# Rework of the token-side tail: routing batch sizes, layout of the turned tokens, and the order of late moment, statistics and weight-split work on three engines

A Trainium2 kernel in raw Bass, reviewed for correctness before it was run.

## The reference

~~~python
import numpy as np
import jax
import jax.numpy as jnp
def _softmax(x, axis=-1):
    return jax.nn.softmax(x, axis=axis)
def _gelu(x):
    return jax.nn.gelu(x, approximate=True)
def _silu(x):
    return jax.nn.silu(x)
def _sigmoid(x):
    return jax.nn.sigmoid(x)
def _layernorm(x, axis=-1, eps=1e-05):
    m = jnp.mean(x, axis=axis, keepdims=True)
    v = jnp.var(x, axis=axis, keepdims=True)
    return (x - m) / jnp.sqrt(v + eps)
def _scatter_add(tgt, idx, src, axis=0):
    return tgt.at[idx].add(src)
def _segment_sum(src, seg, n):
    return jax.ops.segment_sum(src, seg, n)
kernel_name = 'mk_metaformer_d1_conv_nchw2048_r4_f9501d'
def setup_inputs(seed: int=0):
    np.random.seed(seed)
    _w = jnp.asarray
    def _rec_inputs():
        import jax
        import jax.numpy as jnp
        _gk = jax.random.key(seed)
        x = -0.0003929 + 0.9999 * jax.random.normal(jax.random.fold_in(_gk, 1), (4, 512, 16, 32), jnp.float32)
        return x
    x = _rec_inputs()
    def _L0_conv_setup():
        import jax, jax.numpy as jnp
        import numpy as np
        B, L, H, D = (4, 512, 16, 32)
        KERNEL_SIZES = (3, 7, 15)
        C = H * D
        def _causal_dwconv(x_flat, w):
            k = w.shape[-1]
            return jax.lax.conv_general_dilated(x_flat, w, window_strides=(1,), padding=[(k - 1, 0)], dimension_numbers=('NCH', 'OIH', 'NCH'), feature_group_count=x_flat.shape[1])
        key = jax.random.key(seed)
        k0, k1, k2, k3, k4 = jax.random.split(key, 5)
        x = jax.random.normal(k0, (B, L, H, D), dtype=jnp.float32)
        w3 = jax.random.normal(k1, (C, 1, 3), dtype=jnp.float32) * 0.02
        w7 = jax.random.normal(k2, (C, 1, 7), dtype=jnp.float32) * 0.02
        w15 = jax.random.normal(k3, (C, 1, 15), dtype=jnp.float32) * 0.02
        bound = 1.0 / np.sqrt(3 * D)
        w_mix = jax.random.uniform(k4, (D, 3 * D), dtype=jnp.float32, minval=-bound, maxval=bound)
        return {'x': x, 'w3': w3, 'w7': w7, 'w15': w15, 'w_mix': w_mix}
    _L0_conv_all = _L0_conv_setup()
    _L0_conv_in = {k: v for k, v in _L0_conv_all.items() if k in ('w3', 'w7', 'w15', 'w_mix')}
    del _L0_conv_all
    def _L0_ffn_setup():
        import jax, jax.numpy as jnp
        import numpy as np
        NUM_EXPERTS = 8
        TOP_K = 2
        FFN_DIM = 512
        HIDDEN_DIM = 1024
        key = jax.random.key(seed)
        k0, k1, k2, k3, k4 = jax.random.split(key, 5)
        scale = 0.02
        return {'hidden_states': jax.random.normal(k0, (2, 256, FFN_DIM), dtype=jnp.float32), 'gate_w': jax.random.normal(k1, (NUM_EXPERTS, FFN_DIM), dtype=jnp.float32) * scale, 'w1': jax.random.normal(k2, (NUM_EXPERTS, FFN_DIM, HIDDEN_DIM), dtype=jnp.float32) * scale, 'w2': jax.random.normal(k3, (NUM_EXPERTS, HIDDEN_DIM, FFN_DIM), dtype=jnp.float32) * scale, 'w3': jax.random.normal(k4, (NUM_EXPERTS, FFN_DIM, HIDDEN_DIM), dtype=jnp.float32) * scale}
    _L0_ffn_all = _L0_ffn_setup()
    _L0_ffn_in = {k: v for k, v in _L0_ffn_all.items() if k in ('gate_w', 'w1', 'w2', 'w3')}
    del _L0_ffn_all
    return {'x': x, 'L0_conv_w3': _L0_conv_in['w3'], 'L0_conv_w7': _L0_conv_in['w7'], 'L0_conv_w15': _L0_conv_in['w15'], 'L0_conv_w_mix': _L0_conv_in['w_mix'], 'L0_ffn_gate_w': _L0_ffn_in['gate_w'], 'L0_ffn_w1': _L0_ffn_in['w1'], 'L0_ffn_w2': _L0_ffn_in['w2'], 'L0_ffn_w3': _L0_ffn_in['w3']}
def reference(x, L0_conv_w3, L0_conv_w7, L0_conv_w15, L0_conv_w_mix, L0_ffn_gate_w, L0_ffn_w1, L0_ffn_w2, L0_ffn_w3):
    import jax
    import jax.numpy as jnp
    def _L0_conv_ref(x, w3, w7, w15, w_mix):
        import jax, jax.numpy as jnp
        import numpy as np
        B, L, H, D = (4, 512, 16, 32)
        KERNEL_SIZES = (3, 7, 15)
        C = H * D
        def _causal_dwconv(x_flat, w):
            k = w.shape[-1]
            return jax.lax.conv_general_dilated(x_flat, w, window_strides=(1,), padding=[(k - 1, 0)], dimension_numbers=('NCH', 'OIH', 'NCH'), feature_group_count=x_flat.shape[1])
        b, l, h, d = x.shape
        n_scales = 3
        x_flat = x.reshape(b, l, h * d).transpose(0, 2, 1)
        outs = [_causal_dwconv(x_flat, w) for w in (w3, w7, w15)]
        y = jnp.concatenate(outs, axis=1)
        y = y.reshape(b, h, n_scales * d, l).transpose(0, 3, 1, 2)
        return jnp.einsum('blhm,dm->blhd', y, w_mix)
    def _L0_ffn_ref(hidden_states, gate_w, w1, w2, w3):
        import jax, jax.numpy as jnp
        import numpy as np
        NUM_EXPERTS = 8
        TOP_K = 2
        FFN_DIM = 512
        HIDDEN_DIM = 1024
        origin_shape = hidden_states.shape
        x = hidden_states.reshape(-1, FFN_DIM)
        n_tokens = x.shape[0]
        router_logits = x @ gate_w.T
        routing_probs = jax.nn.softmax(router_logits.astype(jnp.float32), axis=-1)
        topk_w, topk_idx = jax.lax.top_k(routing_probs, TOP_K)
        topk_w = topk_w / jnp.sum(topk_w, axis=-1, keepdims=True)
        topk_w = topk_w.astype(x.dtype)
        token_ids = jnp.arange(n_tokens)[:, None]
        full_w = jnp.zeros((n_tokens, NUM_EXPERTS), dtype=x.dtype)
        full_w = full_w.at[token_ids, topk_idx].add(topk_w)
        h = jax.nn.silu(jnp.einsum('nf,efh->enh', x, w1)) * jnp.einsum('nf,efh->enh', x, w3)
        y = jnp.einsum('enh,ehf->enf', h, w2)
        out = jnp.einsum('enf,ne->nf', y, full_w)
        return out.reshape(origin_shape)
    def _gn(v, G=32, eps=1e-05):
        B_, C_, H_, W_ = v.shape
        g = v.reshape(B_, G, C_ // G, H_, W_)
        m = jnp.mean(g, axis=(2, 3, 4), keepdims=True)
        s = jnp.var(g, axis=(2, 3, 4), keepdims=True)
        return ((g - m) / jnp.sqrt(s + eps)).reshape(v.shape)
    def _ln_c(v, eps=1e-06):
        m = jnp.mean(v, axis=1, keepdims=True)
        s = jnp.var(v, axis=1, keepdims=True)
        return (v - m) / jnp.sqrt(s + eps)
    def _ln_t(v, eps=1e-05):
        m = jnp.mean(v, axis=-1, keepdims=True)
        s = jnp.var(v, axis=-1, keepdims=True)
        return (v - m) / jnp.sqrt(s + eps)
    def _to_tokens(v):
        B_, C_, H_, W_ = v.shape
        return v.reshape(B_, C_, H_ * W_).transpose(0, 2, 1)
    def _from_tokens(t, like):
        B_, C_, H_, W_ = like.shape
        return t.transpose(0, 2, 1).reshape(B_, C_, H_, W_)
    x = x + _L0_conv_ref(_ln_c(x), L0_conv_w3, L0_conv_w7, L0_conv_w15, L0_conv_w_mix)
    t = _to_tokens(x)
    t = t + _L0_ffn_ref(_ln_t(t), L0_ffn_gate_w, L0_ffn_w1, L0_ffn_w2, L0_ffn_w3)
    x = _from_tokens(t, x)
    return x
_drawn_inputs = setup_inputs
def setup_inputs(seed=0):
    import zlib
    import numpy as np
    out = dict(_drawn_inputs(seed))
    spreads = {}
    factors = {'L0_conv_w3': 4.47, 'L0_conv_w7': 3.127}
    for name, (base, spread) in spreads.items():
        noise = np.random.default_rng([zlib.crc32(name.encode()), seed]).standard_normal(out[name].shape)
        drawn = base * np.exp(spread * noise) if base else spread * noise
        out[name] = jnp.asarray(drawn.astype(out[name].dtype))
    for name, factor in factors.items():
        out[name] = (out[name] * factor).astype(out[name].dtype)
    return out
~~~

## The kernel before

This version passed the check below.

Parts that the change does not touch are left out, as marked.

~~~python
from contextlib import ExitStack
import concourse.bass as bass
from concourse import mybir
F32 = mybir.dt.float32
F32R = mybir.dt.float32r
I32 = mybir.dt.int32
ALU = mybir.AluOpType
ACT = mybir.ActivationFunctionType
AX_X = mybir.AxisListType.X
P = 128
NB = 4
L = 512
NQ = L // P
D = 32
NBLK = 16
TAPS = (3, 7, 15)
NS = len(TAPS)
LAGS = tuple(NQ * -(-(k + NQ - 1) // NQ) for k in TAPS)
TAP_AT = tuple(NBLK * sum(LAGS[n + 1:]) for n in range(NS))
PAD = max(LAGS) // NQ - 1
WB = 3
WC = 2 * LAGS[1] * D + LAGS[2] * D
XB = 4
NT = NBLK
E = 8
TILES = NT * 2 + E - 1
SLOT_TILES = 2 * -(-(TILES + 2) // 2)
UNITS = 6
TOKENS = NT * P
EPS_C = 1e-6
EPS_T = 1e-5
LONG = 5
STEPS = NS * LONG + NBLK - LONG
ORDER = (0, 1, 5, 2, 6, 3, 7, 4) + tuple(range(8, NT))
BATCHES = ((0, 8), (8, 12), (12, NT))
KB = 1024
RAW = (0, 8 * KB)
W_AT = 16 * KB
XT_AT = W_AT + 128 * KB
F_AT = XT_AT + 32 * KB
K_AT = F_AT + 16 * KB
HI_SLOT = (0, 1, 2, 3, 4, 14)
LO_SLOT = (5, 6, 7, 8, 13, 15)
RAW_SLOT = (9, 10, 11, 12)
HALO = NB * (PAD + P) * 4
def last_step(p):
    return NS * p + NS - 1 if p < LONG else p + 2 * LONG
def post_step(n):
    p = ORDER[n]
    return NS * LONG + p if p < LONG else last_step(p) + 1
def posts(t):
    return [n for n in range(NT) if post_step(n) == t]
def ended(t):
    return [p for p in range(NBLK) if last_step(p) == t]
def parts(t):
    if t < NS * LONG:
        order, head = (2 - t % NS,), NBLK - 1 - t // NS
    else:
        order, head = range(NS), NBLK - 1 - (t - 2 * LONG)
    return [(*divmod(NS * head + j, NBLK), j) for j in order]
def moment_bank(n):
    return 7 if n < BATCHES[0][1] and n % 2 else 4
def logit_bank(n):
    return 6 if BATCHES[1][0] <= n < BATCHES[1][1] else 5
def columns(t):
    return sum(LAGS[n] * D for n, _, _ in parts(t))
def metaformer(nc, xt, taps_d, mix_d, gate_d, units, out):
    with ExitStack() as ctx:
        def at(name, byte, shape, dt=F32):
            with ExitStack() as s:
                if byte:
                    s.enter_context(nc.sbuf_tensor(f"under_{name}", [P, byte // 4], F32))
                return s.enter_context(nc.sbuf_tensor(name, shape, dt))
        def sem(name):
            return ctx.enter_context(nc.semaphore(name))
        xn_dram = nc.dram_tensor("xn_rows", [TOKENS, L], F32, kind="Internal").ap()
        rows_of = [out[P * n:P * n + P, :].rearrange("(b d) (q i) -> (d q) b i", b=NB, q=NQ) for n in range(NT)]
        xn_of = [xn_dram[P * n:P * n + P, :].rearrange("(b d) (q i) -> (d q) b i", b=NB, q=NQ) for n in range(NT)]
        xs_hi = at("xs_hi", W_AT, [P, NBLK, NB, PAD + P], F32R)
        xs_lo = at("xs_lo", W_AT + 40 * KB, [P, NBLK, NB, PAD + P], F32R)
        small_at = W_AT + NBLK * HALO
        taps = at("taps", small_at, [P, NBLK * sum(LAGS)])
        mixT = at("mixT", small_at + 2560, [P, NS, D])
        xs = [at(f"xs{n}", small_at + 2944 + 2 * KB * n, [P, NB, P]) for n in range(2)]
        wc_at = W_AT + 40 * KB + NBLK * HALO
        wc = [at(f"wc{n}", wc_at + 4 * WC * n, [P, WC]) for n in range(WB)]
        wc_hi = [at(f"wc_hi{n}", wc_at + 4 * WC * (WB + n), [P, WC], F32R) for n in range(WB)]
        wc_lo = [at(f"wc_lo{n}", wc_at + 4 * WC * (2 * WB + n), [P, WC], F32R) for n in range(WB)]
        xnT = [at(f"xnT{n}", wc_at + 12 * WC * WB + 2 * KB * n, [P, NQ, P]) for n in range(2)]
        w_raw = ([at(f"w_raw{k}", RAW[k], [P, 4, 512]) for k in range(2)]
                 + [at(f"w_raw{2 + k}", W_AT + 8 * KB * s, [P, 4, 512]) for k, s in enumerate(RAW_SLOT)])
# ... lines 92 to 94 left out
        XT = [at(f"XT{r}", XT_AT + 2 * KB * r, [P, NB, P]) for r in range(NBLK)]
# ... lines 96 to 104 left out
        h = at("h", F_AT + 12 * KB, [P, 2, 512])
        xnb = [at(f"xnb{n}", F_AT + 2 * KB * n, [P, NB, P]) for n in range(XB)]
        h_at = F_AT + 12 * KB
        over = at("over", h_at, [P, E, 16])
# ... lines 109 to 114 left out
        def keep(name, shape, dt=F32):
# ... lines 116 to 120 left out
            return t
        ident, below, ones, iota, sumq = (keep(n, [P, P]) for n in ("ident", "below", "ones", "iota", "sumq"))
        maskq = keep("maskq", [P, NQ])
        eps = keep("eps", [P, 2])
# ... lines 125 to 155 left out
        gate_lo = keep("gate_lo", [P, 2 * NT])
        bn6 = [keep(f"bn6_{n}", [P, NB, 6]) for n in range(4)]
        spread = [keep(f"spread{n}", [P, NB, NQ, 6]) for n in range(4)]
        mv = [keep(f"mv{n}", [P, NB, 2]) for n in range(6)]
        rs = [keep(f"rs{n}", [P, NB]) for n in range(6)]
        nb = [keep(f"nb{n}", [P, NB]) for n in range(6)]
        B = [ctx.enter_context(nc.psum_tensor(f"bank{n}", [P, 512], F32)) for n in range(8)]
        x_in = [sem(f"x_in{r}") for r in range(NBLK)]
# ... lines 164 to 170 left out
        wc_ready, wc_hi_out, wc_lo_out = sem("wc_ready"), sem("wc_hi_out"), sem("wc_lo_out")
        step_ps, resid = sem("step_ps"), sem("resid")
        t_spread, t_hop, t_var, t_sd, t_scale = (sem("t_spread"), sem("t_hop"), sem("t_var"), sem("t_sd"),
                                                 sem("t_scale"))
        xn_ready = sem("xn_ready")
        xn_st = [sem(f"xn_st{n}") for n in range(XB)]
        acc_st = [sem(f"acc_st{n}") for n in range(4)]
        spare_st = sem("spare_st")
        xnT_ps, xnT_out, logit_ps = sem("xnT_ps"), sem("xnT_out"), sem("logit_ps")
        lg_out, mask_ready, count_ps = sem("lg_out"), sem("mask_ready"), sem("count_ps")
        gather_index, add_index = sem("gather_index"), sem("add_index")
        ex_in, ex_out = sem("ex_in"), sem("ex_out")
        slots_hot, slot_ps, gates_hot, gate_ps = sem("slots_hot"), sem("slot_ps"), sem("gates_hot"), sem("gate_ps")
        src_ready, tables_ready, gate_ready = sem("src_ready"), sem("tables_ready"), sem("gate_ready")
        raw_in = [sem(f"raw_in{k}") for k in range(UNITS)]
        hi_ready = [sem(f"hi_ready{k}") for k in range(UNITS)]
        lo_ready = [sem(f"lo_ready{k}") for k in range(UNITS)]
        xg_in, xg_ps, xT_hi_out, xT_lo_out = sem("xg_in"), sem("xg_ps"), sem("xT_hi_out"), sem("xT_lo_out")
        unit_done = sem("unit_done")
# ... lines 190 to 193 left out
        CONSTS = 8
        def high_half(eng, e, k):
            eng.wait_ge(raw_in[k], (e + 1) * 16)
            eng.activation(w_hi[k][:], w_raw[k][:], ACT.Copy).then_inc(hi_ready[k], 1)
        def low_half(eng, e, k):
            eng.wait_ge(hi_ready[k], e + 1)
            eng.tensor_tensor(w_lo[k][:], w_raw[k][:], w_hi[k][:], ALU.subtract).then_inc(lo_ready[k], 1)
        block = ctx.enter_context(nc.Block())
        @block.sync
        def _(sp):
# ... lines 204 to 215 left out
            sp.dma_start(out[TOKENS:, :], XT[0][:].rearrange("p b i -> p (b i)")).then_inc(spare_st, 16)
            for t in range(NS * LONG, STEPS + 2):
                for p in ended(t - 1):
                    store_sum(p)
                for n in posts(t - 1):
                    sp.wait_ge(xn_ready, n + 1)
                    sp.dma_start(xn_of[n], xnb[n % XB][:]).then_inc(xn_st[n % XB], 16)
            sp.wait_ge(step_ps, STEPS)
            sp.wait_ge(wc_lo_out, STEPS)
            for k in range(2, UNITS):
                load_unit(0, k)
            sp.wait_ge(gate_ps, 1)
            with sp.Fori(1, E) as e:
                for k in range(UNITS):
                    sp.wait_ge(lo_ready[k], e)
                    load_unit(e, k)
# ... lines 232 to 236 left out
        def _(pool):
# ... lines 238 to 245 left out
            pool.memset(ones[:], 1.0).then_inc(consts, 1)
            then_next(pool.memset(ident[:], 0.0))
            pool.affine_select(out=ident[:], in_=ident[:], compare_op=ALU.not_equal, fill=1.0, base=0,
                               pattern=[[-1, P]], channel_multiplier=1).then_inc(consts, 1)
            pool.wait_ge(consts, 2)
# ... lines 251 to 255 left out
            def multiply_taps(t):
# ... lines 257 to 259 left out
                for n, blk, j in parts(t):
                    v, first = LAGS[n], TAP_AT[n] + LAGS[n] * blk
                    shape = [P, v // NQ, D, NQ]
                    ins = pool.tensor_tensor(
                        wc[t % WB][:, at_col:at_col + v * D].rearrange("p (a d q) -> p a d q", d=D, q=NQ),
                        taps[:, first:first + v].rearrange("p (a q) -> p a q", q=NQ).unsqueeze(2).broadcast_to(shape),
                        mixT[:, j, :].unsqueeze(1).unsqueeze(3).broadcast_to(shape), ALU.mult)
                    at_col += v * D
# ... lines 268 to 283 left out
            pool.wait_ge(taps_in[1], 16)
            for t in range(WB, STEPS):
                multiply_taps(t)
            def gather(index):
# ... lines 288 to 290 left out
            def pool_tile(t, t1, t2, following):
                last = pool.value_load(tile_last[0:1, bass.ds(t, 1)], min_val=0, max_val=1)
                def next_expert(k):
                    with pool.If_ne(last.val, 0):
                        low_half(pool, following, k)
                next_expert(1)
                pool.wait_ge(xg_ps, t2)
                pool.wait_ge(src_ready, 1)
                pool.tensor_copy(gather_at[:], src_i[:, bass.ds(t2, 1)]).then_inc(gather_index, 1)
                pool.wait_ge(xn_st[XB - 1], 16 * NT // XB)
                pool.wait_ge(gather_index, t2)
                gather(gather_at[:, 0:1])
# ... lines 303 to 307 left out
                pool.indirect_dma_start(
                    out=out, out_offset=bass.IndirectOffsetOnAxis(ap=add_at[:, 0:1], axis=0),
                    in_=y[:], in_offset=None, compute_op=ALU.add).then_inc(y_st, 16)
            for n in range(XB):
                pool.wait_ge(xn_st[n], 16 * NT // XB)
            for n in range(4):
                pool.wait_ge(acc_st[n], 16 * NBLK // 4)
# ... lines 315 to 328 left out
        def _(act):
# ... lines 330 to 333 left out
            act.dma_start(gateT[:], gate_d).then_inc(gate_in, 16)
            def wc_high(t):
                cols = slice(0, columns(t))
                act.wait_ge(wc_ready, t + 1)
                if t >= WB:
                    act.wait_ge(step_ps, t - WB + 1)
                act.activation(wc_hi[t % WB][:, cols], wc[t % WB][:, cols], ACT.Copy).then_inc(wc_hi_out, 1)
            def x_deviation(r):
                act.wait_ge(x_var, r + 1)
                act.wait_ge(consts, 1)
                act.activation(rs[4 + r % 2][:], mv[4 + r % 2][:, :, 1], ACT.Sqrt, bias=eps[:, 0:1], scale=1.0).then_inc(x_sd, 1)
            def x_normal(r):
                act.wait_ge(x_scale, r + 1)
                if r >= 2:
                    act.wait_ge(x_lo_out, r - 1)
                for b in range(NB):
                    ins = act.activation(xs[r % 2][:, b, :], XT[r][:, b, :], ACT.Identity,
                                         bias=nb[4 + r % 2][:, b:b + 1], scale=rs[4 + r % 2][:, b:b + 1])
                ins.then_inc(x_norm, 1)
                act.wait_ge(x_norm, r + 1)
                act.wait_ge(pads, 1)
                act.activation(xs_hi[:, r, :, PAD:], xs[r % 2][:], ACT.Copy).then_inc(x_hi_out, 1)
            def token_turned(n):
                act.wait_ge(xnT_ps, n + 1)
                if n >= 2:
                    act.wait_ge(logit_ps, n - 1)
                act.activation(xnT[n % 2][:].rearrange("p q (b d) -> p b d q", d=D),
                               B[2 + n % 2][:].rearrange("p (b d q) -> p b d q", d=D, q=NQ),
                               ACT.Copy).then_inc(xnT_out, 1)
            def deviation(n):
                act.wait_ge(t_var, n + 1)
                act.activation(rs[n % 4][:], mv[n % 4][:, :, 1], ACT.Sqrt, bias=eps[:, 1:2], scale=1.0).then_inc(t_sd, 1)
            def normal(n):
                act.wait_ge(t_scale, n + 1)
                if n >= XB:
                    act.wait_ge(xn_st[n % XB], 16 * (n // XB))
                    act.wait_ge(xnT_ps, n - XB + 1)
                for b in range(NB):
                    ins = act.activation(xnb[n % XB][:, b, :], XT[ORDER[n]][:, b, :], ACT.Identity,
                                         bias=nb[n % 4][:, b:b + 1], scale=rs[n % 4][:, b:b + 1])
                ins.then_inc(xn_ready, 1)
            wc_high(0)
            x_deviation(0)
            x_normal(0)
            wc_high(1)
            for t in range(STEPS + 3):
                if t + 1 < NBLK:
                    x_deviation(t + 1)
                    x_normal(t + 1)
                for n in posts(t - 2):
                    token_turned(n)
                for n in posts(t - 1):
                    deviation(n)
                for n in posts(t - 1):
                    normal(n)
                if t + 2 < STEPS:
                    wc_high(t + 2)
                for k, freed in ((0, 22), (1, 24)):
                    if t == freed + 1:
                        act.wait_ge(step_ps, freed)
                        high_half(act, 0, k)
            for k in range(2, UNITS):
                high_half(act, 0, k)
            act.wait_ge(ex_in, 1)
            act.activation(ex[:], ex[:], ACT.Exp).then_inc(ex_out, 1)
            act.wait_ge(xg_ps, 1)
            act.activation(xT_hi[:], B[6][:].rearrange("p (q i) -> p q i", i=P), ACT.Copy).then_inc(xT_hi_out, 1)
            def act_tile(t, following):
                last = act.value_load(tile_last[0:1, bass.ds(t, 1)], min_val=0, max_val=1)
                def next_expert(*ks):
                    with act.If_ne(last.val, 0):
                        for k in ks:
                            act.wait_ge(unit_done, t * UNITS + (k + 1))
                            high_half(act, following, k)
                def silu(j):
                    act.wait_ge(unit_done, t * UNITS + (2 * j + 1))
                    act.activation(h[:, j, :], B[2 * j][:], ACT.Silu).then_inc(silu_out, 1)
                def hi(j):
                    act.wait_ge(hT_ps, t * 2 + (j + 1))
                    act.activation(hT_hi[:, j, :, :], B[4 + j][:].rearrange("p (c n) -> p c n", n=P),
                                   ACT.Copy).then_inc(hT_hi_out, 1)
                silu(0)
                next_expert(0, 1)
                silu(1)
                hi(0)
                next_expert(2)
                act.wait_ge(xg_ps, t + 2)
                act.activation(xT_hi[:], B[6][:].rearrange("p (q i) -> p q i", i=P),
                               ACT.Copy).then_inc(xT_hi_out, 1)
                hi(1)
                next_expert(3, 4)
                act.wait_ge(unit_done, t * UNITS + UNITS)
                if isinstance(t, int):
                    act.wait_ge(gate_ready, 1)
                else:
                    act.wait_ge(y_st, t * 16)
                act.activation(y[:].rearrange("p (q i) -> p q i", i=P), B[7][:].rearrange("p (i q) -> p q i", q=NQ),
                               ACT.Copy, scale=slot_gate[:, bass.ds(t, 1)]).then_inc(y_out, 1)
                next_expert(5)
            act.wait_ge(tables_ready, 1)
# ... lines 434 to 440 left out
        def _(pe):
            def x_moments(r):
                pe.wait_ge(x_spread, r + 1)
                pe.matmul(B[6 + r % 2][:, 0:NB * NQ * 6], sumq[:], spread[r % 2][:].rearrange("p b q s -> p (b q s)"),
                          start=True, stop=True).then_inc(x_hop, 1)
            def t_moments(n):
                pe.wait_ge(t_spread, n + 1)
                pe.matmul(B[moment_bank(n)][:, 0:NB * NQ * 6], sumq[:],
                          spread[2 + n % 2][:].rearrange("p b q s -> p (b q s)"),
                          start=True, stop=True).then_inc(t_hop, 1)
            def conv(t, between):
                pe.wait_ge(x_lo_out, min(t + 1, NBLK))
                pe.wait_ge(wc_lo_out, t + 1)
                p = t // NS if t < NS * LONG else t - 2 * LONG
                opens, closes = t >= NS * LONG or t % NS == 0, last_step(p) == t
                if opens and p >= 2:
                    pe.wait_ge(resid, p - 1)
                out_bank = B[p % 2][:].rearrange("p (b i) -> p b i", i=P)
                at_col = 0
                for m, (n, blk, _) in enumerate(parts(t)):
                    if m == 1:
                        between()
                    count, r = LAGS[n] // NQ, NBLK - 1 - blk
                    for a in range(count):
                        cols, at_x = slice(at_col, at_col + P), slice(PAD - a, PAD - a + P)
                        first = opens and m == 0 and a == 0
                        final = closes and m == len(parts(t)) - 1 and a == count - 1
                        pe.matmul(out_bank, wc_hi[t % WB][:, cols], xs_hi[:, r, :, at_x], start=first, stop=False)
                        pe.matmul(out_bank, wc_hi[t % WB][:, cols], xs_lo[:, r, :, at_x], start=False, stop=False)
                        ins = pe.matmul(out_bank, wc_lo[t % WB][:, cols], xs_hi[:, r, :, at_x], start=False, stop=final)
                        at_col += P
                ins.then_inc(step_ps, 1)
            def turn(n):
                pe.wait_ge(xn_ready, n + 1)
                if n >= 2:
                    pe.wait_ge(xnT_out, n - 1)
                for b in range(NB):
                    ins = pe.transpose(B[2 + n % 2][:, P * b:P * b + P], xnb[n % XB][:, b, :], ident[:])
                ins.then_inc(xnT_ps, 1)
            def logit(n):
                pe.wait_ge(xnT_out, n + 1)
                for q in range(NQ):
                    ins = pe.matmul(B[logit_bank(n)][:, E * n:E * n + E], xnT[n % 2][:, q, :], gateT[:, q, :],
                                    start=(q == 0), stop=(q == NQ - 1))
                ins.then_inc(logit_ps, 1)
            def count(g):
                pe.wait_ge(mask_ready, g + 1)
                first, stop = BATCHES[g]
                for at_col, weights in ((0, below), (P, ones)):
                    for j in range(2):
                        ins = pe.matmul(B[7][:, at_col + E * first:at_col + E * stop], weights[:],
                                        masks[:, first:stop, j, :], start=(j == 0), stop=(j == 1))
                ins.then_inc(count_ps, 1)
            pe.wait_ge(consts, 3)
            x_moments(0)
            x_moments(1)
            pe.wait_ge(pads, 2)
            for t in range(STEPS + 3):
                if t == NS * LONG:
                    pe.wait_ge(consts, CONSTS)
                    pe.wait_ge(gate_in, 16)
                if t + 2 < NBLK:
                    x_moments(t + 2)
                for n in posts(t - 3):
                    logit(n)
                for n in posts(t - 1):
                    t_moments(n)
                for g, (_, stop) in enumerate(BATCHES):
                    if t == post_step(stop - 1) + 4:
                        count(g)
                def turns():
                    for n in posts(t - 2):
                        turn(n)
                if t >= STEPS or len(parts(t)) == 1:
                    turns()
                if t < STEPS:
                    conv(t, turns)
            logit(NT - 1)
            count(len(BATCHES) - 1)
            for a in range(2 * NT):
                if a % NT == 0:
                    pe.wait_ge(slots_hot, a // NT + 1)
                ins = pe.matmul(B[7][:, 0:SLOT_TILES], row_hot[:, a, :], hot_token[:, a, :],
                                start=(a == 0), stop=(a == 2 * NT - 1))
            ins.then_inc(slot_ps, 1)
            def slot_weights():
                pe.wait_ge(gates_hot, 1)
                for a in range(2 * NT):
                    ins = pe.matmul(B[5][:, 0:2 * SLOT_TILES], row_hot[:, a, :],
                                    hot_gate[:, a, :, :].rearrange("p v t -> p (v t)"),
                                    start=(a == 0), stop=(a == 2 * NT - 1))
                ins.then_inc(gate_ps, 1)
            def turn_tokens(n):
                pe.wait_ge(xg_in, n * 16)
                for q in range(NQ):
                    ins = pe.transpose(B[6][:, P * q:P * q + P], xg[:, q, :], ident[:])
                ins.then_inc(xg_ps, 1)
            def product(bank, stat_hi, stat_lo, k, c, start, stop):
# ... lines 539 to 542 left out
            def pe_tile(t, split):
# ... lines 544 to 548 left out
                def turn_h(j):
                    pe.wait_ge(h_out, t * 2 + (j + 1))
                    for c in range(4):
                        ins = pe.transpose(B[4 + j][:, P * c:P * c + P], h[:, j, P * c:P * c + P], ident[:])
                    ins.then_inc(hT_ps, 1)
                def down(j, chunks):
# ... lines 555 to 585 left out
        def _(dve):
# ... lines 587 to 591 left out
            def spread_moments(rows, slot):
                for b in range(NB):
                    ins = dve.bn_stats(bn6[slot][:, b, :], rows[:, b, :])
                then_next(ins)
                shape = [P, NB, NQ, 6]
                return dve.tensor_tensor(spread[slot][:], bn6[slot][:].unsqueeze(2).broadcast_to(shape),
                                         maskq[:].unsqueeze(1).unsqueeze(3).broadcast_to(shape), ALU.mult)
            def join_moments(bank, out_slot):
                for b in range(NB):
                    ins = dve.bn_aggr(mv[out_slot][:, b, :], B[bank][:, NQ * 6 * b:NQ * 6 * (b + 1)])
                return ins
# ... lines 603 to 626 left out
            def add_conv(p):
                dve.wait_ge(step_ps, last_step(p) + 1)
                ins = dve.tensor_tensor(XT[p][:], B[p % 2][:].rearrange("p (b i) -> p b i", i=P), XT[p][:], ALU.add)
                ins.then_inc(resid, 1)
            def t_stats(n):
                dve.wait_ge(resid, ORDER[n] + 1)
                if n >= 2:
# ... lines 634 to 649 left out
            def mask_batch(g):
                first, stop = BATCHES[g]
                tiles, n = slice(first, stop), stop - first
                lg, top = logits[:, tiles, :], top1[:, tiles]
                dve.wait_ge(logit_ps, stop)
                then_next(dve.tensor_copy(lg, B[logit_bank(first)][:, E * first:E * stop].rearrange("p (t e) -> p t e", e=E)))
                then_next(dve.tensor_reduce(top, lg, AX_X, ALU.max))
                then_next(pick_first(lg, top, masks[:, tiles, 0, :]))
                then_next(dve.scalar_tensor_tensor(out=rest[:, 0:n, :], in0=masks[:, tiles, 0, :], scalar=-3.0e38, in1=lg,
                                                   op0=ALU.mult, op1=ALU.add))
                then_next(dve.tensor_reduce(top2[:, 0:n], rest[:, 0:n, :], AX_X, ALU.max))
                pick_first(rest[:, 0:n, :], top2[:, 0:n], masks[:, tiles, 1, :]).then_inc(mask_ready, 1)
            def rank_batch(g):
                first, stop = BATCHES[g]
                tiles, pairs, n = slice(first, stop), slice(2 * first, 2 * stop), stop - first
                dve.wait_ge(count_ps, g + 1)
                then_next(dve.tensor_copy(counts[:, :, tiles, :], B[7][:, 0:2 * P].rearrange(
                    "p (v t e) -> p v t e", v=2, e=E)[:, :, tiles, :]))
                for m in range(first, stop):
                    then_next(dve.tensor_tensor(running[:, m + 1, :], running[:, m, :], counts[:, 1, m, :], ALU.add))
                then_next(dve.tensor_tensor(base[:, tiles, :], counts[:, 0, tiles, :], running[:, tiles, :], ALU.add))
                shape = [P, n, 2, E]
                then_next(dve.tensor_tensor(picked[:, tiles, :, :], masks[:, tiles, :, :],
                                            base[:, tiles, :].unsqueeze(2).broadcast_to(shape), ALU.mult))
                then_next(dve.tensor_reduce(rank[:, pairs], picked[:, tiles, :, :].rearrange("p t j e -> p (t j) e"),
                                            AX_X, ALU.add))
                then_next(dve.tensor_copy(rank_i[:, 2, pairs], rank[:, pairs]))
                dve.tensor_scalar(rank_i[:, 0, pairs], rank_i[:, 2, pairs], 7, None, ALU.arith_shift_right)
                then_next(dve.tensor_scalar(rank_i[:, 1, pairs], rank_i[:, 2, pairs], P - 1, None, ALU.bitwise_and))
                then_next(dve.tensor_copy(rank_f[:, :, pairs], rank_i[:, 0:2, pairs]))
            def hot_rows(g):
                first, stop = BATCHES[g]
                pairs, n = slice(2 * first, 2 * stop), 2 * (stop - first)
                for p in range(first // 2, stop // 2):
                    dve.wait_ge(acc_st[p % 4], 16 * (p // 4 + 1))
                dve.wait_ge(spare_st, 16)
                return dve.tensor_tensor(row_hot[:, pairs, :], iota[:].unsqueeze(1).broadcast_to([P, n, P]),
                                         rank_f[:, 1, pairs].unsqueeze(2).broadcast_to([P, n, P]), ALU.is_equal)
            dve.wait_ge(consts, 2)
            then_next(dve.tensor_reduce(maskq[:], ident[:].rearrange("p (d q) -> p q d", q=NQ), AX_X, ALU.add))
            dve.memset(running[:, 0, :], 0.0)
            x_stats(0)
            x_stats(1)
            x_join(0)
            x_scales(0)
            for t in range(NS * LONG):
                x_join(t + 1)
                if t + 2 < NBLK:
                    x_stats(t + 2)
                x_scales(t + 1)
                wc_low(t)
                x_low(t)
                for p in ended(t - 2):
                    if p < LONG - 1:
                        add_conv(p)
            x_low(NBLK - 1)
            wc_low(NS * LONG)
            dve.wait_ge(consts, CONSTS)
            then_next(dve.tensor_tensor(earlier[:], rank8[:].unsqueeze(1).broadcast_to([P, E, E]),
                                        rank8[:].unsqueeze(2).broadcast_to([P, E, E]), ALU.is_gt))
            for t in range(NS * LONG, STEPS + 2):
                for p in ended(t - 1):
                    add_conv(p)
                for n in posts(t - 1):
                    t_join(n)
                for n in posts(t):
                    t_stats(n)
                for n in posts(t - 1):
                    t_scales(n)
                if t + 1 < STEPS:
                    wc_low(t + 1)
                for g, (_, stop) in enumerate(BATCHES[:-1]):
                    if t == post_step(stop - 1) + 3:
                        mask_batch(g)
                    if t == post_step(stop - 1) + 4:
                        rank_batch(g)
                        hot_rows(g)
                if t == 24:
                    low_half(dve, 0, 0)
            mask_batch(len(BATCHES) - 1)
            rank_batch(len(BATCHES) - 1)
            hot_rows(len(BATCHES) - 1)
            cnt = running[:, NT, :]
            then_next(dve.tensor_tensor(over[:], cnt.unsqueeze(2).broadcast_to([P, E, 16]),
                                        thresholds[:].unsqueeze(1).broadcast_to([P, E, 16]), ALU.is_gt))
            then_next(dve.tensor_reduce(ntile[:], over[:], AX_X, ALU.add))
            then_next(dve.tensor_scalar(ntile[:], ntile[:], 1.0, None, ALU.max))
            then_next(dve.tensor_tensor(upto[:], earlier[:], ntile[:].unsqueeze(1).broadcast_to([P, E, E]), ALU.mult))
            then_next(dve.tensor_reduce(start_t[:], upto[:], AX_X, ALU.add))
            then_next(dve.tensor_tensor(picked[:], masks[:], start_t[:].unsqueeze(1).unsqueeze(1)
                                        .broadcast_to([P, NT, 2, E]), ALU.mult))
            then_next(dve.tensor_reduce(tile_f[:], picked[:].rearrange("p t j e -> p (t j) e"), AX_X, ALU.add))
            then_next(dve.tensor_tensor(tile_f[:], tile_f[:], rank_f[:, 0, :], ALU.add))
            for p in range(8, NBLK):
                dve.wait_ge(acc_st[p % 4], 16 * (p // 4 + 1))
            for k in range(2):
                tiles, pairs = slice(8 * k, 8 * k + 8), slice(NT * k, NT * k + NT)
                shape = [P, NT, SLOT_TILES]
                then_next(dve.tensor_tensor(hot[:, pairs, :], iota[:, 0:SLOT_TILES].unsqueeze(1).broadcast_to(shape),
                                            tile_f[:, pairs].unsqueeze(2).broadcast_to(shape), ALU.is_equal))
                shape = [P, NT // 2, 2, SLOT_TILES]
                dve.tensor_tensor(hot_token[:, pairs, :].rearrange("p (t j) s -> p t j s", j=2),
                                  hot[:, pairs, :].rearrange("p (t j) s -> p t j s", j=2),
                                  tokid[:, tiles].unsqueeze(2).unsqueeze(3).broadcast_to(shape),
                                  ALU.mult).then_inc(slots_hot, 1)
            then_next(dve.tensor_tensor(end[:], start_t[:], ntile[:], ALU.add))
            then_next(dve.tensor_tensor(passed[0:1], iota[0:1, 0:SLOT_TILES].unsqueeze(2).broadcast_to([1, SLOT_TILES, E]),
                                        end[0:1, :].unsqueeze(1).broadcast_to([1, SLOT_TILES, E]), ALU.is_ge))
            expert, live, following = (te[0:1, k, :] for k in range(3))
            then_next(dve.tensor_reduce(expert, passed[0:1], AX_X, ALU.add))
            low_half(dve, 0, 1)
            dve.wait_ge(slot_ps, 1)
            dve.tensor_scalar(src_i[:], B[7][:, 0:SLOT_TILES], 1.0, 0.0, ALU.subtract, ALU.max).then_inc(src_ready, 1)
            dve.tensor_copy(number[:], B[7][:, 0:SLOT_TILES])
            dve.tensor_scalar(live, expert, float(E), None, ALU.is_lt)
            then_next(dve.tensor_scalar(following, expert, 1.0, None, ALU.add))
            dve.tensor_tensor(tile_expert[:], following[:, 0:TILES], live[:, 0:TILES], ALU.mult)
            dve.tensor_copy(all_tiles[:], end[0:1, E - 1:E])
            then_next(dve.tensor_scalar(expert, expert, float(E - 1), None, ALU.min))
            dve.tensor_tensor(tile_last[:], expert[:, 1:TILES + 1], expert[:, 0:TILES], ALU.subtract)
            then_next(dve.tensor_scalar(empty[:], number[:], 0.0, None, ALU.is_equal))
            then_next(dve.tensor_tensor(empty[:], empty[:], spare[:], ALU.mult))
            dve.scalar_tensor_tensor(out=dst_i[:], in0=number[:], scalar=-1.0, in1=empty[:],
# ... lines 773 to 798 left out
            def dve_tile(t, following):
                last = dve.value_load(tile_last[0:1, bass.ds(t, 1)], min_val=0, max_val=1)
                def next_expert(*ks):
                    with dve.If_ne(last.val, 0):
                        for k in ks:
                            low_half(dve, following, k)
                def gate_up(j):
                    dve.wait_ge(silu_out, t * 2 + (j + 1))
                    dve.wait_ge(unit_done, t * UNITS + (2 * j + 2))
                    dve.tensor_tensor(h[:, j, :], B[2 * j + 1][:], h[:, j, :], ALU.mult).then_inc(h_out, 1)
                def rest_of_hT(j):
# ... lines 810 to 818 left out
                next_expert(2, 3, 4, 5)
            for k in range(2, UNITS):
                low_half(dve, 0, k)
            dve.wait_ge(gate_ps, 1)
            then_next(dve.tensor_copy(slot_gate[:], B[5][:, SLOT_TILES:2 * SLOT_TILES]))
# ... lines 824 to 830 left out
def kernel(**inputs):
# ... lines 832 to 849 left out
    laid = {
        "x": x.reshape(NB, P, NQ, NBLK, D).transpose(4, 2, 3, 0, 1)[:, :, ::-1].reshape(P, NBLK, NB, P),
        "taps": _np.concatenate([lagged(n, f"L0_conv_w{TAPS[n]}") for n in (2, 1, 0)], axis=1),
        "mix": _np.repeat(_np.asarray(inputs["L0_conv_w_mix"]).reshape(D, NS, D).transpose(2, 1, 0), NQ, axis=0),
        "gate": _np.asarray(inputs["L0_ffn_gate_w"]).reshape(E, P, NQ).transpose(1, 2, 0),
        "units": _np.stack([unit(k) for k in range(UNITS)], axis=1),
    }
    nc = _bacc.Bacc("TRN2", target_bir_lowering=False, num_devices=1)
    arrays, args = {}, []
    for name, value in laid.items():
        a = _np.ascontiguousarray(value)
        arrays[f"in_{name}"] = a
        args.append(nc.dram_tensor(f"in_{name}", a.shape, _mybir.dt.from_np(a.dtype), kind="ExternalInput").ap())
    args.append(nc.dram_tensor("out_x", (TOKENS + P, L), F32, kind="ExternalOutput").ap())
    metaformer(nc, *args)
    r = _run(nc, [arrays], core_ids=[0])
    rows = r.results[0]["out_x"][:TOKENS].reshape(NT, NB, D, NQ, P)
    heads = _np.empty((NBLK, NB, D, NQ, P), rows.dtype)
    for n, p in enumerate(ORDER):
        heads[NBLK - 1 - p] = rows[n]
    return _np.ascontiguousarray(heads.transpose(1, 4, 3, 0, 2)).reshape(inputs["x"].shape)
~~~

## The change

The change shortens the stretch between the last convolution steps and the expert loop. The transposes now write PSUM directly in the `(q b d)` layout the logits need, so ScalarE's evacuation becomes a flat copy, and the middle routing batch closes one tile earlier. In the last steps the token statistics and their cross-partition matmul are issued ahead of older work, so the final tile's chain starts sooner. Weight-split work and the last `row_hot` rows move to places where they no longer delay that chain.

~~~diff
--- before.py
+++ after.py
@@ -31,9 +31,9 @@
 EPS_T = 1e-5
 LONG = 5
 STEPS = NS * LONG + NBLK - LONG
 ORDER = (0, 1, 5, 2, 6, 3, 7, 4) + tuple(range(8, NT))
-BATCHES = ((0, 8), (8, 12), (12, NT))
+BATCHES = ((0, 8), (8, 11), (11, NT))
 KB = 1024
 RAW = (0, 8 * KB)
 W_AT = 16 * KB
 XT_AT = W_AT + 128 * KB
@@ -356,11 +356,9 @@
             def token_turned(n):
                 act.wait_ge(xnT_ps, n + 1)
                 if n >= 2:
                     act.wait_ge(logit_ps, n - 1)
-                act.activation(xnT[n % 2][:].rearrange("p q (b d) -> p b d q", d=D),
-                               B[2 + n % 2][:].rearrange("p (b d q) -> p b d q", d=D, q=NQ),
-                               ACT.Copy).then_inc(xnT_out, 1)
+                act.activation(xnT[n % 2][:].rearrange("p q i -> p (q i)"), B[2 + n % 2][:], ACT.Copy).then_inc(xnT_out, 1)
             def deviation(n):
                 act.wait_ge(t_var, n + 1)
                 act.activation(rs[n % 4][:], mv[n % 4][:, :, 1], ACT.Sqrt, bias=eps[:, 1:2], scale=1.0).then_inc(t_sd, 1)
             def normal(n):
@@ -387,13 +385,12 @@
                 for n in posts(t - 1):
                     normal(n)
                 if t + 2 < STEPS:
                     wc_high(t + 2)
-                for k, freed in ((0, 22), (1, 24)):
-                    if t == freed + 1:
-                        act.wait_ge(step_ps, freed)
-                        high_half(act, 0, k)
-            for k in range(2, UNITS):
+                if t == 23:
+                    act.wait_ge(step_ps, 22)
+                    high_half(act, 0, 0)
+            for k in range(1, UNITS):
                 high_half(act, 0, k)
             act.wait_ge(ex_in, 1)
             act.activation(ex[:], ex[:], ACT.Exp).then_inc(ex_out, 1)
             act.wait_ge(xg_ps, 1)
@@ -473,10 +470,11 @@
             def turn(n):
                 pe.wait_ge(xn_ready, n + 1)
                 if n >= 2:
                     pe.wait_ge(xnT_out, n - 1)
+                turned = B[2 + n % 2][:].rearrange("p (q b d) -> p b d q", q=NQ, b=NB)
                 for b in range(NB):
-                    ins = pe.transpose(B[2 + n % 2][:, P * b:P * b + P], xnb[n % XB][:, b, :], ident[:])
+                    ins = pe.transpose(turned[:, b, :, :], xnb[n % XB][:, b, :], ident[:])
                 ins.then_inc(xnT_ps, 1)
             def logit(n):
                 pe.wait_ge(xnT_out, n + 1)
                 for q in range(NQ):
@@ -500,12 +498,16 @@
                     pe.wait_ge(consts, CONSTS)
                     pe.wait_ge(gate_in, 16)
                 if t + 2 < NBLK:
                     x_moments(t + 2)
+                if t >= STEPS:
+                    for n in posts(t - 1):
+                        t_moments(n)
                 for n in posts(t - 3):
                     logit(n)
-                for n in posts(t - 1):
-                    t_moments(n)
+                if t < STEPS:
+                    for n in posts(t - 1):
+                        t_moments(n)
                 for g, (_, stop) in enumerate(BATCHES):
                     if t == post_step(stop - 1) + 4:
                         count(g)
                 def turns():
@@ -679,9 +681,9 @@
                 then_next(dve.tensor_copy(rank_f[:, :, pairs], rank_i[:, 0:2, pairs]))
             def hot_rows(g):
                 first, stop = BATCHES[g]
                 pairs, n = slice(2 * first, 2 * stop), 2 * (stop - first)
-                for p in range(first // 2, stop // 2):
+                for p in range(first // 2, -(-stop // 2)):
                     dve.wait_ge(acc_st[p % 4], 16 * (p // 4 + 1))
                 dve.wait_ge(spare_st, 16)
                 return dve.tensor_tensor(row_hot[:, pairs, :], iota[:].unsqueeze(1).broadcast_to([P, n, P]),
                                          rank_f[:, 1, pairs].unsqueeze(2).broadcast_to([P, n, P]), ALU.is_equal)
@@ -709,12 +711,16 @@
                                         rank8[:].unsqueeze(2).broadcast_to([P, E, E]), ALU.is_gt))
             for t in range(NS * LONG, STEPS + 2):
                 for p in ended(t - 1):
                     add_conv(p)
+                if t >= STEPS:
+                    for n in posts(t):
+                        t_stats(n)
                 for n in posts(t - 1):
                     t_join(n)
-                for n in posts(t):
-                    t_stats(n)
+                if t < STEPS:
+                    for n in posts(t):
+                        t_stats(n)
                 for n in posts(t - 1):
                     t_scales(n)
                 if t + 1 < STEPS:
                     wc_low(t + 1)
@@ -723,13 +729,11 @@
                         mask_batch(g)
                     if t == post_step(stop - 1) + 4:
                         rank_batch(g)
                         hot_rows(g)
-                if t == 24:
-                    low_half(dve, 0, 0)
+            low_half(dve, 0, 0)
             mask_batch(len(BATCHES) - 1)
             rank_batch(len(BATCHES) - 1)
-            hot_rows(len(BATCHES) - 1)
             cnt = running[:, NT, :]
             then_next(dve.tensor_tensor(over[:], cnt.unsqueeze(2).broadcast_to([P, E, 16]),
                                         thresholds[:].unsqueeze(1).broadcast_to([P, E, 16]), ALU.is_gt))
             then_next(dve.tensor_reduce(ntile[:], over[:], AX_X, ALU.add))
@@ -742,8 +746,10 @@
             then_next(dve.tensor_tensor(tile_f[:], tile_f[:], rank_f[:, 0, :], ALU.add))
             for p in range(8, NBLK):
                 dve.wait_ge(acc_st[p % 4], 16 * (p // 4 + 1))
             for k in range(2):
+                if k == 1:
+                    hot_rows(len(BATCHES) - 1)
                 tiles, pairs = slice(8 * k, 8 * k + 8), slice(NT * k, NT * k + NT)
                 shape = [P, NT, SLOT_TILES]
                 then_next(dve.tensor_tensor(hot[:, pairs, :], iota[:, 0:SLOT_TILES].unsqueeze(1).broadcast_to(shape),
                                             tile_f[:, pairs].unsqueeze(2).broadcast_to(shape), ALU.is_equal))
~~~

## The check

The check is the build for the chip, then a run in the instruction-level simulator with its race detector on. The run must end, and the outputs must be finite and agree with the reference within bounds. The ways it can end:

A. it passes
B. a data race: two accesses to the same memory (SBUF, PSUM or DRAM) that nothing orders, a PSUM bank conflict among them
C. a semaphore race: a wait that different increments can meet, or an increment or clear that is not ordered with a wait and can change what the wait sees
D. deadlock or hang: instructions wait on each other for ever, whether the build finds the cycle, the simulator stops, or the run times out
E. NaN or inf turns up in an output or on the way
F. wrong values: finite, but they differ from the reference by more than the check allows
G. a read of memory that was never written or still holds another tile's data, or an access out of bounds
H. the build refuses the kernel: no space, an operand or instruction that the hardware rules do not allow, or a check of the builder such as low-precision accumulation
I. the chip stops the program with an error

## The review, before the run

Step numbers used below: `STEPS` is 26. `post_step` gives tile 10 step 21, 11 step 22, 12 step 23, 13 step 24, 14 step 25 and 15 step 26.

**Moment bank, highest risk.** `moment_bank(n)` returns 4 for every n ≥ 8, so tiles 14 and 15 share columns 0:96 of `B[4]`. PE writes them in `t_moments(n)`, whose only wait is `pe.wait_ge(t_spread, n + 1)`. VectorE reads them through `join_moments` in `t_join(n)`.

No semaphore tells PE that the bank has been read. The old protection was VectorE program order: `t_join(n-1)` ran before `t_stats(n)`, so seeing tile n's `t_spread` implied that the previous read was over.

The new branch reverses this for t ≥ 26. At VectorE t=26 the order is `add_conv(15)`, `t_stats(15)`, `t_join(14)`. `t_spread` therefore reaches 16 before the four `bn_aggr` reads of tile 14 are issued.

PE at t=26 runs `t_moments(14)`, `logit(12)`, `turn(13)`. At t=27 it starts with `t_moments(15)`. The waits passed by then are `t_spread` 16, `xnT_out` 13 and `xn_ready` 14. The last reaches back only to `t_scales(13)`, at VectorE t=25.

`turn(14)`, which would imply `t_join(14)` through `xn_ready` 15, comes after `t_moments(15)`. In the other direction, `t_join(14)` needs only `t_hop` ≥ 15, which holds before and after the overwrite. The hidden body of `t_stats` cannot help, because anything in it still precedes `t_join(14)` on an in-order queue.

So the tile-15 matmul into `B[4]` and the tile-14 reads of `B[4]` are unordered. They are also close in time: the same spread instruction releases both. The Trainium skill's PSUM page says a TensorE write meeting a VectorE read in one bank and quadrant is a collision and must be guarded with a semaphore. Tile 14 could also take tile 15's moments.

**Logit banks.** Tile 11 now goes to bank 5. `logit(11)` is at PE t=25, after `count(0)` at t=23, which waits for `mask_ready` 1 and hence for VectorE's read of bank 5. Batch 1 uses bank 6 for tiles 8 to 10 and reads it after `logit_ps` 11. Safe.

**Count bank 7.** `count(1)` moves to PE t=25 and waits for `mask_ready` 2. `mask_batch(1)` is at VectorE t=24, after `rank_batch(0)` at t=23. Safe.

**`row_hot` over XT.** Assuming the hidden placement puts two tiles on each XT row, batch (8,11) covers rows 4 and 5 and batch (11,16) covers rows 5 to 7. The rounded-up range waits for those stores. The late `hot_rows` writes pairs 22 to 31, and PE needs them only after `slots_hot` 2, which follows. Safe.

**`w_hi[1]` over `xs_hi` rows 3 to 7.** The explicit `step_ps` 24 wait is gone. ScalarE now reaches this write after `token_turned(15)`, whose `xnT_ps` 16 comes from a PE transpose issued after `conv(25)`. Safe. `low_half(dve, 0, 0)` still waits for `hi_ready[0]`.

**Turned layout.** `turned[:, b, :, :]` walks d with step 1 and q with step 128, matching input partitions `(d q)`. Element q·128+b·32+d equals flat `xnT`. The output is fp32, so the pairing rule for narrow transposes does not apply. The matmul in `count` already pairs a 2-D output with a 3-D operand, so a builder refusal is unlikely, though `transpose` itself is unseen.

**Deadlock.** VectorE t=24 waits for `logit(10)`, which PE issues before `conv(24)`. `conv(25)` needs `wc_low(25)`, issued before `mask_batch(1)`. `t_join(14)` needs `t_moments(14)`, first at PE t=26. No cycle.

**Semaphore counts.** Totals per tile and per batch are unchanged.

**Numerics and uninitialised reads.** Arithmetic is unchanged and every batch column is written before its read.

Least trusted place: the swapped `t_stats(15)` and `t_join(14)` against `t_moments(15)` on `B[4]`.

A 6%, B 85%, C 1%, D 1%, E 0.5%, F 2.5%, G 0.5%, H 3%, I 0.5%.

Forecast: B.

## The result

The version failed with a data race.

~~~text
PsumBankConflict: PSUM bank conflict (core 0): PE WRITE(bank4) and the earlier DVE READ(bank4) both use PSUM bank 4, partitions 0-31, and nothing orders them: the earlier instruction is DVE instruction #458 and engine PE is only synchronized with DVE instructions through #454. Two engines may not access one 2048-byte PSUM bank within the same 32-partition quadrant at the same time, reads included and whether or not their bytes overlap (here partitions 0-127 on DVE and 0-127 on PE): the bank is one single-ported RAM per partition and the hardware does not arbitrate. On trn2 the NEFF runs to completion and NRT reports TRAINIUM_NC_ERROR_TYPE_PSUM_COLLISION (NRT_EXEC_COMPLETED_WITH_ERR, code 1004), a colliding read can return corrupted data and a colliding Activation or DVE write is mostly dropped; measured for every pairing of a PE write, an Activation read or write and a DVE read or write in one block, clean across quadrants and across banks. Order the two with a semaphore wait, or put them on different banks. (neuron-cc's scheduler fences such pairs, in a pass concourse does not run; Tile serializes the accesses to each PSUM bank.)
Prior Instruction I-2953 : DVE BNStatsAggregate out=[dt.float32@mv2_set+6:[[8, 128], [1, 2]]] in=[dt.float32@bank4_set+72:[[512, 128], [1, 24]]]  update:S[t_var]++1
Current Instruction I-1839 :  PE Matmult wait:S[t_spread]>=16 out=[dt.float32@bank4_set:[[512, 128], [1, 96]]] in=[dt.float32@spread3_set:[[96, 128], [1, 96]], dt.float32@sumq_set:[[128, 128], [1, 128]]] start_tensor_calc=True stop_tensor_calc=True tile_size=(128, 128) tile_position=(0, 0)  update:S[t_hop]++1
~~~

## The repair

A later version passed the same check. Against the failing version:

~~~diff
--- before.py
+++ after.py
@@ -53,18 +53,20 @@
 def ended(t):
     return [p for p in range(NBLK) if last_step(p) == t]
 def parts(t):
     if t < NS * LONG:
         order, head = (2 - t % NS,), NBLK - 1 - t // NS
     else:
         order, head = range(NS), NBLK - 1 - (t - 2 * LONG)
     return [(*divmod(NS * head + j, NBLK), j) for j in order]
 def moment_bank(n):
+    if n == NT - 1:
+        return 6
     return 7 if n < BATCHES[0][1] and n % 2 else 4
 def logit_bank(n):
     return 6 if BATCHES[1][0] <= n < BATCHES[1][1] else 5
 def columns(t):
     return sum(LAGS[n] * D for n, _, _ in parts(t))
 def metaformer(nc, xt, taps_d, mix_d, gate_d, units, out):
     with ExitStack() as ctx:
         def at(name, byte, shape, dt=F32):
             with ExitStack() as s:
~~~

## Why

**The fault.** In the failing version `moment_bank(n)` returns 4 for every n ≥ 8, so tiles 14 and 15 use the same columns 0:96 of `B[4]`. PE writes them in `t_moments(n)`, whose only wait is `pe.wait_ge(t_spread, n + 1)`. VectorE reads them through `join_moments`. No semaphore tells PE directly that the reads are over.

Before the change VectorE's program order did that job. Within a step `t_join(n)` for `posts(t - 1)` came before `t_stats(n)` for `posts(t)`. From tile 9 on, when tile n's spread raised `t_spread`, tile n-1's reads already lay ahead of it in the same queue.

The change moves `t_stats` ahead of `t_join` under `if t >= STEPS:`. `STEPS` is 26, `post_step(14)` is 25 and `post_step(15)` is 26. At VectorE t=26 the order becomes `t_stats(15)`, then `t_join(14)`. The count that frees PE, 16, now arrives before the four `bn_aggr` of tile 14.

**The message.** The waiting matmul shows `wait:S[t_spread]>=16` and reads `spread3`, which is `spread[2 + 15 % 2]`: tile 15. The prior instruction writes `mv2_set+6` and reads `bank4_set+72`. Here 14 % 4 is 2, 3·2 is 6 and 3·24 is 72, so it is the last `bn_aggr` of tile 14. The tool says PE is synchronized only through #454 while the read is #458. Four `bn_aggr` after tile 15's spread fit that gap, though the numbering of #454 is inferred.

PE's other waits do not reach the read. The latest `xn_ready` count PE has waited for is 14, in `turn(13)`, and that goes back to `t_scales(13)` at VectorE t=25.

**PE's own reordering** is probably not needed for the fault. With the old PE order `logit(13)` would precede `t_moments(15)`, but its chain also reaches back only to `xn_ready` 14. `turn(14)` follows in either order. This variant was not run.

**The repair.** Its only change is two lines in `moment_bank`: `if n == NT - 1:` and `return 6`. Tile 15's matmul and its join now use bank 6, so the write and tile 14's reads no longer share a bank. This is a cure, since the two may now overlap freely, and the early `t_stats(15)` is kept.

Bank 6 is free at that point. It last held the logits of tiles 8 to 10, which `mask_batch(1)` copies out at VectorE t=24, ahead of the `t_spread` increment to 16 at t=26. The next writer is `turn_tokens`. The printed chain for gathered tokens runs through `slots_hot`, `slot_ps` and `src_ready`, all after VectorE's t=27; the first gather's own lines are left out, but the passing run covers them.

Tiles 13 and 14 still share bank 4 safely. `t_stats(14)` runs at t=25, below `STEPS`, so `t_join(13)` still precedes it.

**The rest of the change** is the new batches, the turned layout, the moved weight splits and the moved `hot_rows`. All of it stays in the passing version and has no part in the fault. The evidence does not settle whether the failing version's output values would also have been wrong.

## On a chip

It can do harm on a chip: the Trainium skill's PSUM page says a TensorE write and a VectorE read on one bank and quadrant are not arbitrated, raise a collision error with status 1004, and can give the reader wrong data. Because the tile-15 matmul overwrites the very columns that tile 14's `bn_aggr` reads, tile 14 could also be normalized with tile 15's moments if the write lands first. How often the two would overlap in time on hardware is not shown.

## The review in hindsight

The review was right, and it named the pair that the tool reported: the tile-15 matmul into `B[4]` against tile 14's reads. The deciding step was asking what the single wait in `t_moments` really proves. The review put it as "No semaphore tells PE that the bank has been read. The old protection was VectorE program order", then counted the steps to show that at t=26 the new branch puts `t_stats(15)` ahead of `t_join(14)`.

It also closed the way out by listing PE's other waits and showing that `turn(14)`, the first to imply the read, comes after `t_moments(15)`.

One small flaw is that it states that `t_join(14)` "needs only `t_hop` ≥ 15" as fact, although the body of `t_join` is left out above. The forecast leans on it, since a wait for `t_hop` 16 would order the two; but that wait would have deadlocked the earlier passing version, where `t_join(14)` came before `t_stats(15)`.

## What to carry to other kernels

When two steps on one in-order engine are swapped, list each semaphore increment that moves earlier and ask which reads its waiters had taken as finished. A "data ready" count often serves silently as "buffer free" too, and it loses that meaning as soon as the producer runs ahead of the previous read. For PSUM, check this per bank and quadrant; giving the early item another bank, as the repair did, can let the reordering stay, but check that bank's earlier and later users for order as well.
